# A change to a kernel

A Trainium2 kernel in raw Bass. Each change is traced through the code before it is run; then its result is given, and at the end why.

## The inputs

The reference program's inputs, by name, type and shape:

~~~text
dense_ctx: float32 [2048, 16]
ids: int32 [2048, 32]
tbl_0: float32 [12500, 64]
tbl_1: float32 [12500, 64]
tbl_2: float32 [12500, 64]
tbl_3: float32 [1250, 64]
tbl_4: float32 [12500, 64]
tbl_5: float32 [12500, 64]
tbl_6: float32 [12500, 64]
tbl_7: float32 [125000, 64]
tbl_8: float32 [12500, 64]
tbl_9: float32 [1250, 64]
tbl_10: float32 [1000, 64]
tbl_11: float32 [1000, 64]
tbl_12: float32 [1250, 64]
tbl_13: float32 [1000, 64]
tbl_14: float32 [1250, 64]
tbl_15: float32 [1250, 64]
tbl_16: float32 [1250, 64]
tbl_17: float32 [12500, 64]
tbl_18: float32 [1000, 64]
tbl_19: float32 [12500, 64]
tbl_20: float32 [12500, 64]
tbl_21: float32 [125000, 64]
tbl_22: float32 [1000, 64]
tbl_23: float32 [1250, 64]
tbl_24: float32 [1000, 64]
tbl_25: float32 [1250, 64]
tbl_26: float32 [1000, 64]
tbl_27: float32 [1000, 64]
tbl_28: float32 [12500, 64]
tbl_29: float32 [12500, 64]
tbl_30: float32 [1000, 64]
tbl_31: float32 [12500, 64]
W_top1: float32 [512, 512]
b_top1: float32 [512]
W_top2: float32 [512, 256]
b_top2: float32 [256]
W_top3: float32 [256, 1]
~~~

## The kernel

This version passes the check below.

~~~python
from contextlib import ExitStack
from itertools import count
import numpy as np
import concourse.bass as bass
from concourse import mybir
BATCH, FIELDS, DIM, DENSE = 2048, 32, 64, 16
HIDDEN1, HIDDEN2 = 512, 256
P = 128
TILES = 2
SUPER = TILES * P
SUPERS = BATCH // SUPER
HALF = FIELDS // 2
QUAD = P // FIELDS
QUADS = SUPER // QUAD
WARM_FIRST, WARM_NEXT, WARM_LAST = 40, 10, 32
BATCH_Q = 8
GRAM_BATCHES = QUADS // BATCH_Q
GROUP_F = 4
GROUPS = FIELDS // GROUP_F
CHUNKS = HALF // QUAD
OT1, OT2 = HIDDEN1 // P, HIDDEN2 // P
VOCAB = [12500, 12500, 12500, 1250, 12500, 12500, 12500, 125000, 12500, 1250, 1000, 1000, 1250, 1000, 1250, 1250,
         1250, 12500, 1000, 12500, 12500, 125000, 1000, 1250, 1000, 1250, 1000, 1000, 12500, 12500, 1000, 12500]
LOOKED_UP = sorted(range(FIELDS), key=lambda f: (VOCAB[f], f))[:14]
GATHERED = [f for f in range(FIELDS) if f not in LOOKED_UP]
SLOT_FIELD = LOOKED_UP + GATHERED
UNITS = len(LOOKED_UP)
FIRST_UNITS = 12
GATHERED_FIRST = [sum(slot >= FIRST_UNITS for slot in range(g * GROUP_F, (g + 1) * GROUP_F)) for g in range(GROUPS)]
GATHERS_IN = [sum(slot >= UNITS for slot in range(g * GROUP_F, (g + 1) * GROUP_F)) for g in range(GROUPS)]
TP = 125
SPAN = [VOCAB[f] // TP for f in LOOKED_UP]
SPAN_MAX = max(SPAN)
assert max(VOCAB[f] for f in LOOKED_UP) < 2048
SPAN_AT = [sum(SPAN[:u]) for u in range(UNITS + 1)]
PARTS = 3
RING = 4
PIECES = [(0, 3), (3, 6), (6, 9), (9, UNITS)]
assert all(SPAN[a] == SPAN[b - 1] for a, b in PIECES)
PIECE_OF = [p for p, (a, b) in enumerate(PIECES) for _ in range(a, b)]
TURN_UNITS = [[]] + [[u] for u in range(GROUPS - 1)]
GRAM_UNITS = [[7, 8], [9, 10], [11, 12], [13]]
assert [u for units in TURN_UNITS + GRAM_UNITS for u in units] == list(range(UNITS))
GRAM_UNITS += [[]] * (GRAM_BATCHES - len(GRAM_UNITS))
READY_MADE = 3
assert READY_MADE < RING and READY_MADE <= PIECES[0][1] and not any(GRAM_UNITS[GRAM_BATCHES - READY_MADE + 1:])
CONVERT_BEFORE = range(GRAM_BATCHES - len(PIECES), GRAM_BATCHES)
assert not any(GRAM_UNITS[CONVERT_BEFORE[0] + 2:])
SP_MOVES = 10
PAUSE = 384
MOVES = [(i, jq) for i in range(QUAD) for jq in range(QUAD)]
LAYER1_BEFORE, LAYER2_BEFORE, LAYER3_BEFORE = (4, 5), 6, 7
EMPTY = 2 * GROUPS
GRAM_EMPTY = 2
Y_EMPTY = 2
def slot_meaning():
    pair = {}
    for a in range(FIELDS):
        for b in range(a + 1, FIELDS):
            pair[a, b] = len(pair)
    rows = np.zeros((P, CHUNKS), np.int64)
    second = np.zeros((FIELDS, HALF), np.int32)
    for n in range(FIELDS):
        for j in range(HALF):
            second[n, j] = j <= n if n < HALF else n - HALF < j
            other = HALF + j if second[n, j] else j
            if n == HALF + j:
                row = len(pair) + j
            else:
                row = pair[tuple(sorted((SLOT_FIELD[n], SLOT_FIELD[other])))]
            rows[(j // CHUNKS) * FIELDS + n, j % CHUNKS] = row
    assert sorted(rows.ravel()) == list(range(HIDDEN1))
    return rows, np.tile(second, (QUAD, QUAD))
def build(nc, ids, tables, dense, w1, b1, w2, b2, w3, identity, second, looked_ids, first_rows, out):
    fp32, i32, bf16, fp16 = mybir.dt.float32, mybir.dt.int32, mybir.dt.bfloat16, mybir.dt.float16
    ALU, ACT, AX = mybir.AluOpType, mybir.ActivationFunctionType, mybir.AxisListType
    ids_v = ids.rearrange("(s t p) f -> s p t f", t=TILES, p=P)
    ctx = ExitStack()
    with ctx:
        def sb(name, shape, dt):
            return ctx.enter_context(nc.sbuf_tensor(name, shape, dt))
        def ps(name, shape, dt):
            return ctx.enter_context(nc.psum_tensor(name, shape, dt))
        def sem(name):
            return ctx.enter_context(nc.semaphore(name))
        index = sb("index", [P, SUPERS, TILES, FIELDS], i32)
        rows = sb("rows", [P, 2, FIELDS, TILES, DIM], fp32)
        emb_t = sb("emb_t", [P, P, FIELDS], fp32)
        folded = sb("folded", [P, 2, QUAD, HALF, QUADS], fp32)
        pairs = sb("pairs", [P, 2, QUAD, CHUNKS, QUADS], fp32)
        h1 = sb("h1", [P, OT1, SUPER], fp32)
        h2 = sb("h2", [P, OT2, SUPER], fp32)
        y = sb("y", [1, BATCH], fp32)
        pause = sb("pause", [P, PAUSE], fp32)
        w1_sb = sb("w1_sb", [P, CHUNKS, HIDDEN1], fp32)
        w2_sb = sb("w2_sb", [P, OT1, HIDDEN2], fp32)
        w3_sb = sb("w3_sb", [P, OT2], fp32)
        b1_sb = sb("b1_sb", [P, OT1], fp32)
        b2_sb = sb("b2_sb", [P, OT2], fp32)
        ident_sb = sb("ident_sb", [P, P], fp32)
        second_sb = sb("second_sb", [P, QUAD * HALF], i32)
        split_sb = sb("split_sb", [TP, SPAN_AT[-1], PARTS, DIM], bf16)
        first_sb = sb("first_sb", [TP, len(PIECES)], fp32)
        ids32 = sb("ids32", [TP, UNITS, SUPER], i32)
        place = sb("place", [TP, UNITS, SUPER], fp16)
        onehot = sb("onehot", [TP, RING, SPAN_MAX, SUPER], bf16)
        spare = [emb_t[0:TP].rearrange("p b f -> p (b f)"), folded[0:TP, 1].rearrange("p i j q -> p (i j q)"),
                 folded[0:TP, 0].rearrange("p i j q -> p (i j q)")]
        per_spare = (UNITS + 2) // 3
        whole = [spare[u // per_spare][:, (SPAN_AT[u] - SPAN_AT[u - u % per_spare]) * DIM:
                                       (SPAN_AT[u + 1] - SPAN_AT[u - u % per_spare]) * DIM] for u in range(UNITS)]
        residue = [h1[0:TP].rearrange("p o b -> p (o b)"), pairs[0:TP, 0].rearrange("p i j q -> p (i j q)")]
        turn_ps = ps("turn_ps", [P, 2, GROUP_F, P], fp32)
        gram_ps = ps("gram_ps", [P, 2, TILES, BATCH_Q // TILES, 2, QUAD * HALF], fp32)
        mlp_ps = ps("mlp_ps", [P, 2, 2, SUPER], fp32)
        turn_bank = [mlp_ps[:, h].rearrange("p a b -> p (a b)").rearrange("p (k b) -> p k b", k=GROUP_F)
                     for h in range(2)] + [turn_ps[:, 0], turn_ps[:, 1]]
        first_index_loaded = sem("first_index_loaded")
        index_loaded = sem("index_loaded")
        rows_landed = [[sem(f"rows_landed_{p}_{g}") for g in range(GROUPS)] for p in range(2)]
        weights_loaded = sem("weights_loaded")
        ident_loaded = sem("ident_loaded")
        second_loaded = sem("second_loaded")
        turned = sem("turned")
        turned_drained = sem("turned_drained")
        turned_by_dve = sem("turned_by_dve")
        gram_ready = sem("gram_ready")
        first_copied = sem("first_copied")
        second_copied = sem("second_copied")
        pairs_moved = sem("pairs_moved")
        moved_by_pool = sem("moved_by_pool")
        dense_placed = [sem("dense_placed_even"), sem("dense_placed_odd")]
        layer1_ready = sem("layer1_ready")
        h1_ready = sem("h1_ready")
        layer2_ready = sem("layer2_ready")
        h2_ready = sem("h2_ready")
        layer3_ready = sem("layer3_ready")
        y_ready = sem("y_ready")
        y_stored = sem("y_stored")
        whole_loaded = [sem(f"whole_loaded_{u}") for u in range(UNITS)]
        first_loaded = sem("first_loaded")
        ids32_first = [sem(f"ids32_first_{p}") for p in range(len(PIECES))]
        ids32_loaded = sem("ids32_loaded")
        ids_converted = sem("ids_converted")
        high_split = sem("high_split")
        high_taken = sem("high_taken")
        middle_split = sem("middle_split")
        table_split = sem("table_split")
        onehot_ready = sem("onehot_ready")
        lookup_ready = sem("lookup_ready")
        looked_up = sem("looked_up")
        paused = sem("paused")
        folds_begun = sem("folds_begun")
        block = ctx.enter_context(nc.Block())
        ids_v = ids.rearrange("(s t p) f -> s p t f", t=TILES, p=P)
        WEIGHTS = 5
        def move_cells(engine, i, jq, parity):
            return engine.dma_start(pairs[FIELDS * jq:FIELDS * (jq + 1), parity, i],
                                    folded[FIELDS * i:FIELDS * (i + 1), parity, i, CHUNKS * jq:CHUNKS * (jq + 1), :])
        @block.sync
        def _(sp):
            sp.dma_start(index[:, 0], ids_v[0]).then_inc(first_index_loaded, 16)
            sp.dma_start(first_sb[:], first_rows).then_inc(first_loaded, 16)
            sp.dma_start(ident_sb[:], identity).then_inc(ident_loaded, 16)
            for u, f in enumerate(LOOKED_UP):
                sp.dma_start(whole[u], tables[f].rearrange("(p c) d -> p (c d)", p=TP)).then_inc(whole_loaded[u], 16)
                if u < len(PIECES):
                    us = slice(*PIECES[u])
                    sp.dma_start(ids32[:, us], looked_ids[0:1, us].to_broadcast([TP, PIECES[u][1] - PIECES[u][0], SUPER])
                                 ).then_inc(ids32_first[u], 16)
            sp.dma_start(index[:, 1:], ids_v[1:].rearrange("s p t f -> p s t f")).then_inc(index_loaded, 16)
            sp.dma_start(second_sb[:], second).then_inc(second_loaded, 16)
            for to, of in ((w1_sb, w1), (b1_sb, b1), (w2_sb, w2), (b2_sb, b2), (w3_sb, w3)):
                sp.dma_start(to[:], of).then_inc(weights_loaded, 16)
            def rearrange_pairs(s, parity, own=len(MOVES)):
                sp.wait_ge(second_copied, GRAM_EMPTY + GRAM_BATCHES * (s + 1))
                for i, jq in MOVES[:own]:
                    move_cells(sp, i, jq, parity).then_inc(pairs_moved, 16)
                sp.wait_ge(pairs_moved, 16 * (len(MOVES) * s + own))
                if own < len(MOVES):
                    sp.wait_ge(moved_by_pool, 16 * (len(MOVES) - own))
                for jj in range(CHUNKS):
                    sp.dma_start(pairs[HALF + jj:P:FIELDS + CHUNKS, parity, :, jj, :],
                                 dense[s].rearrange("(a b) (i q) -> b a i q", b=CHUNKS, i=QUAD)[jj]
                                 ).then_inc(dense_placed[parity], 16)
            def refill_ids32(s):
                sp.wait_ge(ids_converted, len(PIECES) * s)
                sp.dma_start(ids32[:], looked_ids[bass.ds(s, 1)].to_broadcast([TP, UNITS, SUPER])
                             ).then_inc(ids32_loaded, 16)
            refill_ids32(1)
            with sp.Fori(0, SUPERS // 2 - 1) as pair:
                refill_ids32(2 * pair + 2)
                rearrange_pairs(2 * pair, 0)
                refill_ids32(2 * pair + 3)
                rearrange_pairs(2 * pair + 1, 1)
            refill_ids32(SUPERS)
            rearrange_pairs(SUPERS - 2, 0)
            rearrange_pairs(SUPERS - 1, 1, own=SP_MOVES)
            sp.wait_ge(y_ready, Y_EMPTY + SUPERS)
            sp.dma_start(out.rearrange("b o -> o b"), y[:]).then_inc(y_stored, 16)
            sp.wait_ge(y_stored, 16)
        @block.gpsimd
        def _(pool):
            pauses = count()
            def gather(s, begin=UNITS):
                for slot in range(begin, FIELDS):
                    f = SLOT_FIELD[slot]
                    if s >= 2 and (slot == begin or slot % GROUP_F == 0):
                        pool.wait_ge(turned_drained, EMPTY + GROUPS * (s - 2) + slot // GROUP_F + 1)
                    for t in range(TILES):
                        nc.gpsimd.indirect_dma_start(
                            rows[:, s % 2, slot, t, :], None, tables[f][:, :],
                            bass.IndirectOffsetOnAxis(index[:, s, t, f:f + 1], 0),
                        ).then_inc(rows_landed[s % 2][slot // GROUP_F], 16)
                        before = next(pauses)
                        if before:
                            pool.wait_ge(paused, before)
                        nc.gpsimd.memset(pause[:], 0.0).then_inc(paused, 1)
            pool.wait_ge(first_index_loaded, 16)
            gather(0, begin=FIRST_UNITS)
            pool.wait_ge(index_loaded, 16)
            for s in range(1, SUPERS):
                gather(s)
            pool.wait_ge(second_copied, GRAM_EMPTY + GRAM_BATCHES * SUPERS)
            for i, jq in MOVES[SP_MOVES:]:
                move_cells(pool, i, jq, 1).then_inc(moved_by_pool, 16)
        @block.tensor
        def _(pe):
            def transpose_group(s, parity, turn, g, banks):
                if g == 0:
                    pe.wait_ge(looked_up, FIRST_UNITS + UNITS * s)
                if GATHERED_FIRST[g]:
                    more = (1 - parity) * (GATHERED_FIRST[g] - GATHERS_IN[g])
                    pe.wait_ge(rows_landed[parity][g], 16 * TILES * (GATHERS_IN[g] * (turn + 1) + more))
                if g == 1:
                    pe.wait_ge(y_ready, Y_EMPTY + s - 1)
                if g >= banks and banks == 2:
                    pe.wait_ge(turned_drained, EMPTY + GROUPS * s + g - 1)
                elif g >= banks:
                    if g % 2:
                        pe.wait_ge(turned_by_dve, (g - 1) // 2 - 1)
                    else:
                        pe.wait_ge(turned_drained, EMPTY + GROUPS * s + g // 2 - 1)
                for k in range(GROUP_F):
                    last = nc.tensor.transpose(turn_bank[g % banks][:, k, :],
                                               rows[:, parity, GROUP_F * g + k].rearrange("p t d -> p (t d)"), ident_sb[:])
                last.then_inc(turned, 1)
            def look_up(s, u, first=False):
                n = u if first else UNITS * s - (UNITS - FIRST_UNITS) + u
                if first or u >= FIRST_UNITS:
                    pe.wait_ge(table_split, u + 1)
                if u >= 2:
                    pe.wait_ge(looked_up, n - 1)
                pe.wait_ge(onehot_ready, n + 1)
                for t in range(TILES):
                    for c in range(SPAN[u]):
                        last = nc.tensor.matmul(
                            turn_ps[:, u % 2].rearrange("p k b -> p (k b)")[:, t * PARTS * DIM:(t + 1) * PARTS * DIM],
                            onehot[:, u % RING, c, P * t:P * (t + 1)],
                            split_sb[:, SPAN_AT[u] + c].rearrange("p a d -> p (a d)"),
                            start=(c == 0), stop=(c == SPAN[u] - 1))
                last.then_inc(lookup_ready, 1)
            def gram_batch(s, k):
                pe.wait_ge(second_copied, GRAM_EMPTY + GRAM_BATCHES * s + k - 1)
                for u in range(BATCH_Q):
                    quad = BATCH_Q * k + u
                    t, q = u % TILES, (BATCH_Q * k + u) // TILES
                    e = emb_t[DIM * t:DIM * (t + 1), QUAD * q:QUAD * (q + 1), :]
                    last = nc.tensor.matmul(gram_ps[:, k % 2, t, u // TILES].rearrange("p h ij -> p (h ij)"),
                                            e.rearrange("p b f -> p (b f)"),
                                            e.rearrange("p b (h j) -> p h b j", h=2),
                                            start=True, stop=True)
                last.then_inc(gram_ready, 1)
            def layer1_tile(s, o, parity, turn):
                if o == 0:
                    pe.wait_ge(dense_placed[parity], 16 * CHUNKS * (turn + 1))
                if o == OT1 // 2:
                    pe.wait_ge(y_ready, Y_EMPTY + s)
                for jj in range(CHUNKS):
                    last = nc.tensor.matmul(mlp_ps[:, o // 2, o % 2, :], w1_sb[:, jj, P * o:P * (o + 1)],
                                            pairs[:, parity, :, jj, :], start=(jj == 0), stop=(jj == CHUNKS - 1))
                if o % 2:
                    last.then_inc(layer1_ready, 1)
            def layer2(s):
                for o in range(OT2):
                    for k in range(OT1):
                        if o == 0 and k != 1:
                            pe.wait_ge(h1_ready, OT1 * s + max(k + 1, 2))
                        last = nc.tensor.matmul(mlp_ps[:, 0, o, :], w2_sb[:, k, P * o:P * (o + 1)], h1[:, k, :],
                                                start=(k == 0), stop=(k == OT1 - 1))
                last.then_inc(layer2_ready, 1)
            def layer3(s):
                for k in range(OT2):
                    pe.wait_ge(h2_ready, OT2 * s + k + 1)
                    last = nc.tensor.matmul(mlp_ps[0:1, 1, 0, :], w3_sb[:, k:k + 1], h2[:, k, :],
                                            start=(k == 0), stop=(k == OT2 - 1))
                last.then_inc(layer3_ready, 1)
            def stay_warm(products):
                for _ in range(products):
                    nc.tensor.transpose(gram_ps[:, 0, 0].rearrange("p u h ij -> p (u h ij)")[:, 0:P], ident_sb[:], ident_sb[:])
            def step(s, parity, turn, mlp=True, ahead=True):
                for g in range(GROUPS):
                    if ahead:
                        for u in TURN_UNITS[g]:
                            look_up(s + 1, u)
                    if not ahead and g == GROUPS - 1:
                        pe.wait_ge(second_copied, GRAM_EMPTY + GRAM_BATCHES * s)
                        stay_warm(WARM_LAST)
                    transpose_group(s, parity, turn, g, 2 if ahead else 4)
                if not ahead:
                    stay_warm(WARM_NEXT)
                for k in range(GRAM_BATCHES):
                    if ahead:
                        for u in GRAM_UNITS[k]:
                            look_up(s + 1, u)
                    if k == 0:
                        if ahead:
                            pe.wait_ge(turned_drained, EMPTY + GROUPS * (s + 1))
                        else:
                            pe.wait_ge(turned_drained, EMPTY + GROUPS * s + GROUPS // 2)
                            pe.wait_ge(turned_by_dve, GROUPS // 2)
                    if mlp and k in LAYER1_BEFORE:
                        for o in range(OT1 // 2):
                            layer1_tile(s - 1, OT1 // 2 * LAYER1_BEFORE.index(k) + o, 1 - parity, turn - 1 + parity)
                    if mlp and k == LAYER2_BEFORE:
                        layer2(s - 1)
                    if mlp and k == LAYER3_BEFORE:
                        layer3(s - 1)
                    gram_batch(s, k)
            pe.wait_ge(ident_loaded, 16)
            for u in range(FIRST_UNITS):
                stay_warm(WARM_FIRST if u == 0 else WARM_NEXT)
                look_up(0, u, first=True)
            step(0, 0, 0, mlp=False)
            pe.wait_ge(weights_loaded, 16 * WEIGHTS)
            with pe.Fori(0, SUPERS // 2 - 1) as pair:
                step(2 * pair + 1, 1, pair)
                step(2 * pair + 2, 0, pair + 1)
            step(SUPERS - 1, 1, SUPERS // 2 - 1, mlp=False, ahead=False)
            for s in (SUPERS - 2, SUPERS - 1):
                for o in range(OT1):
                    layer1_tile(s, o, s % 2, s // 2)
                layer2(s)
                layer3(s)
        def drain_turned(engine, copy, done, s, g, banks):
            engine.wait_ge(turned, GROUPS * s + g + 1)
            copy(emb_t[:, :, GROUP_F * g:GROUP_F * (g + 1)],
                 turn_bank[g % banks].rearrange("p f b -> p b f")).then_inc(done, 1)
        def part(u, which):
            return split_sb[:, SPAN_AT[u]:SPAN_AT[u + 1], which, :]
        def table_rows(u, flat):
            return flat[:, 0:SPAN[u] * DIM].rearrange("p (c d) -> p c d", d=DIM)
        @block.scalar
        def _(act):
            act.sem_inc(turned_drained, EMPTY)
            def layer1_half(s, half):
                act.wait_ge(layer1_ready, 2 * s + half + 1)
                for o in (2 * half, 2 * half + 1):
                    nc.scalar.activation(h1[:, o, :], mlp_ps[:, half, o % 2, :], ACT.Relu,
                                         bias=b1_sb[:, o:o + 1]).then_inc(h1_ready, 1)
            def convert(s, piece, first=False):
                if first:
                    act.wait_ge(ids32_first[piece], 16)
                elif piece == 0:
                    act.wait_ge(ids32_loaded, 16 * s)
                us = slice(*PIECES[piece])
                nc.scalar.activation(place[:, us, :], ids32[:, us, :], ACT.Identity,
                                     bias=first_sb[:, piece:piece + 1]).then_inc(ids_converted, 1)
            def layer2_drain(s):
                act.wait_ge(layer2_ready, s + 1)
                for o in range(OT2):
                    nc.scalar.activation(h2[:, o, :], mlp_ps[:, 0, o, :], ACT.Relu,
                                         bias=b2_sb[:, o:o + 1]).then_inc(h2_ready, 1)
            def step(s, parity, mlp=True, ahead=True):
                for g in range(0, GROUPS, 1 if ahead else 2):
                    drain_turned(act, nc.scalar.copy, turned_drained, s, g, 2 if ahead else 4)
                for k in range(GRAM_BATCHES):
                    if mlp and k in LAYER1_BEFORE:
                        layer1_half(s - 1, LAYER1_BEFORE.index(k))
                    if mlp and k == LAYER2_BEFORE:
                        layer2_drain(s - 1)
                    if ahead and k in CONVERT_BEFORE:
                        convert(s + 2, CONVERT_BEFORE.index(k))
                    act.wait_ge(gram_ready, GRAM_BATCHES * s + k + 1)
                    nc.scalar.copy(folded[:, parity, :, :, BATCH_Q * k:BATCH_Q * (k + 1)].rearrange("p i j (q t) -> p (i j) q t", t=TILES),
                                   gram_ps[:, k % 2, :, :, 0, :].rearrange("p t q ij -> p ij q t")).then_inc(first_copied, 1)
            def high(u):
                act.wait_ge(whole_loaded[u], 16)
                nc.scalar.copy(part(u, 0), table_rows(u, whole[u])).then_inc(high_split, 1)
            def middle(u):
                act.wait_ge(high_taken, u + 1)
                nc.scalar.copy(part(u, 1), table_rows(u, residue[u % 2])).then_inc(middle_split, 1)
            act.wait_ge(first_loaded, 16)
            convert(0, 0, first=True)
            high(0)
            high(1)
            for piece in range(1, len(PIECES)):
                convert(0, piece, first=True)
            for u in range(UNITS):
                middle(u)
                if u + 2 < UNITS:
                    high(u + 2)
            act.wait_ge(onehot_ready, FIRST_UNITS)
            for piece in range(len(PIECES)):
                convert(1, piece)
            step(0, 0, mlp=False)
            act.wait_ge(weights_loaded, 16 * WEIGHTS)
            with act.Fori(0, SUPERS // 2 - 1) as pair:
                step(2 * pair + 1, 1)
                step(2 * pair + 2, 0)
            step(SUPERS - 1, 1, mlp=False, ahead=False)
            for s in (SUPERS - 2, SUPERS - 1):
                layer1_half(s, 0)
                layer1_half(s, 1)
                layer2_drain(s)
        @block.vector
        def _(dve):
            dve.sem_inc(second_copied, GRAM_EMPTY)
            dve.sem_inc(y_ready, Y_EMPTY)
            def layer3_drain(s):
                dve.wait_ge(layer3_ready, s + 1)
                nc.vector.tensor_copy(y[:, bass.ds(s * SUPER, SUPER)].rearrange("o (t q i) -> o i q t", i=QUAD, t=TILES),
                                      mlp_ps[0:1, 1, 0, :].rearrange("o (i q t) -> o i q t", i=QUAD, t=TILES)).then_inc(y_ready, 1)
            def make_onehot(s, u):
                dve.wait_ge(ids_converted, len(PIECES) * s + PIECE_OF[u] + 1)
                for c in range(SPAN[u]):
                    last = nc.vector.tensor_scalar(onehot[:, u % RING, c, :], place[:, u, :],
                                                   float(c), None, ALU.is_equal)
                last.then_inc(onehot_ready, 1)
            def add_parts(s, u, parity, first=False):
                dve.wait_ge(lookup_ready, (u if first else UNITS * s - (UNITS - FIRST_UNITS) + u) + 1)
                nc.vector.reduce_sum(
                    rows[:, parity, u, :, :],
                    turn_ps[:, u % 2].rearrange("p k b -> p (k b)")[:, 0:TILES * PARTS * DIM]
                    .rearrange("p (t a d) -> p t d a", t=TILES, a=PARTS), AX.X).then_inc(looked_up, 1)
            def follow(s, units, parity):
                for u in units:
                    add_parts(s, u, parity)
                    if u + READY_MADE < UNITS:
                        make_onehot(s, u + READY_MADE)
            def step(s, parity, mlp=True, ahead=True):
                if not ahead:
                    for g in range(1, GROUPS, 2):
                        drain_turned(dve, nc.vector.tensor_copy, turned_by_dve, s, g, 4)
                if ahead:
                    for g in range(GROUPS):
                        follow(s + 1, TURN_UNITS[g], 1 - parity)
                for k in range(GRAM_BATCHES):
                    if ahead:
                        follow(s + 1, GRAM_UNITS[k], 1 - parity)
                        if k >= GRAM_BATCHES - READY_MADE:
                            make_onehot(s + 2, k - (GRAM_BATCHES - READY_MADE))
                    if mlp and k == LAYER3_BEFORE:
                        layer3_drain(s - 1)
                    dve.wait_ge(first_copied, GRAM_BATCHES * s + k + 1)
                    dve.sem_inc(folds_begun, 1)
                    nc.vector.copy_predicated(
                        folded[:, parity, :, :, BATCH_Q * k:BATCH_Q * (k + 1)].rearrange("p i j (q t) -> p (i j) q t", t=TILES),
                        second_sb[:].unsqueeze(2).unsqueeze(2).to_broadcast([P, QUAD * HALF, BATCH_Q // TILES, TILES]),
                        gram_ps[:, k % 2, :, :, 1, :].rearrange("p t q ij -> p ij q t")).then_inc(second_copied, 1)
            def take_high(u):
                if u >= 2:
                    dve.wait_ge(table_split, u - 1)
                dve.wait_ge(high_split, u + 1)
                nc.vector.tensor_tensor(table_rows(u, residue[u % 2]), table_rows(u, whole[u]), part(u, 0),
                                        ALU.subtract).then_inc(high_taken, 1)
            def low(u):
                dve.wait_ge(middle_split, u + 1)
                nc.vector.tensor_tensor(part(u, 2), table_rows(u, residue[u % 2]), part(u, 1),
                                        ALU.subtract).then_inc(table_split, 1)
            take_high(0)
            for u in range(UNITS):
                if RING <= u < FIRST_UNITS:
                    add_parts(0, u - RING, 0, first=True)
                if u < FIRST_UNITS:
                    make_onehot(0, u)
                if u + 1 < UNITS:
                    take_high(u + 1)
                low(u)
            for u in range(FIRST_UNITS - RING, FIRST_UNITS):
                add_parts(0, u, 0, first=True)
            for u in range(READY_MADE):
                make_onehot(1, u)
            dve.wait_ge(second_loaded, 16)
            step(0, 0, mlp=False)
            with dve.Fori(0, SUPERS // 2 - 1) as pair:
                step(2 * pair + 1, 1)
                step(2 * pair + 2, 0)
            step(SUPERS - 1, 1, mlp=False, ahead=False)
            layer3_drain(SUPERS - 2)
            layer3_drain(SUPERS - 1)
def kernel(**inputs):
    import concourse.bacc as bacc
    from concourse.bass_utils import run_bass_kernel_spmd
    nc = bacc.Bacc("TRN2", target_bir_lowering=False, num_devices=1)
    arrays = {}
    def given(name, a):
        a = np.ascontiguousarray(a)
        arrays[name] = a
        return nc.dram_tensor(name, a.shape, mybir.dt.from_np(a.dtype), kind="ExternalInput").ap()
    rows, second = slot_meaning()
    x = {k: np.asarray(v) for k, v in inputs.items()}
    ids = given("ids", x["ids"])
    tables = [given(f"tbl_{f}", x[f"tbl_{f}"]) for f in range(FIELDS)]
    dense = given("dense", x["dense_ctx"].reshape(SUPERS, TILES, P // QUAD, QUAD, DENSE).transpose(0, 4, 3, 2, 1)
                  .reshape(SUPERS, DENSE, SUPER))
    w1 = given("w1", x["W_top1"][rows])
    b1 = given("b1", x["b_top1"].reshape(OT1, P).T)
    w2 = given("w2", x["W_top2"].reshape(OT1, P, HIDDEN2).transpose(1, 0, 2))
    b2 = given("b2", x["b_top2"].reshape(OT2, P).T)
    w3 = given("w3", x["W_top3"].reshape(OT2, P).T)
    identity = given("identity", np.eye(P, dtype=np.float32))
    second = given("second", second)
    looked_ids = x["ids"][:, LOOKED_UP].reshape(SUPERS, SUPER, UNITS).transpose(0, 2, 1)
    looked_ids = given("looked_ids", np.concatenate([looked_ids, looked_ids[-1:]]))
    first_rows = given("first_rows", np.stack([-SPAN[a] * np.arange(TP, dtype=np.float32) for a, _ in PIECES], axis=1))
    out = nc.dram_tensor("out", (BATCH, 1), mybir.dt.float32, kind="ExternalOutput").ap()
    build(nc, ids, tables, dense, w1, b1, w2, b2, w3, identity, second, looked_ids, first_rows, out)
    return run_bass_kernel_spmd(nc, [arrays], core_ids=[0]).results[0]["out"]
~~~

## The check

Each version is built for the chip and then run in the instruction-level simulator with its race detector on. The run must end, and the outputs must be finite and agree with the reference within bounds. A version can fail by a data race, a semaphore race, a deadlock, NaN or inf, wrong values, a read of memory that it has not written, or a refusal by the build. The simulator fills memory that was never written with NaN and refuses most reads of bytes that still belong to an earlier tile.

## Change 1, to the kernel above

~~~diff
--- before.py
+++ after.py
@@ -31,21 +31,20 @@
 TP = 125
 SPAN = [VOCAB[f] // TP for f in LOOKED_UP]
 SPAN_MAX = max(SPAN)
+SPANS = sorted(set(SPAN))
+CODE_AT = {span: sum(SPANS[:n]) for n, span in enumerate(SPANS)}
 assert max(VOCAB[f] for f in LOOKED_UP) < 2048
 SPAN_AT = [sum(SPAN[:u]) for u in range(UNITS + 1)]
 PARTS = 3
 RING = 4
-PIECES = [(0, 3), (3, 6), (6, 9), (9, UNITS)]
-assert all(SPAN[a] == SPAN[b - 1] for a, b in PIECES)
-PIECE_OF = [p for p, (a, b) in enumerate(PIECES) for _ in range(a, b)]
+FIRST_PIECES = [(0, 4), (4, UNITS)]
+PIECE_OF = [p for p, (a, b) in enumerate(FIRST_PIECES) for _ in range(a, b)]
 TURN_UNITS = [[]] + [[u] for u in range(GROUPS - 1)]
 GRAM_UNITS = [[7, 8], [9, 10], [11, 12], [13]]
 assert [u for units in TURN_UNITS + GRAM_UNITS for u in units] == list(range(UNITS))
 GRAM_UNITS += [[]] * (GRAM_BATCHES - len(GRAM_UNITS))
 READY_MADE = 3
-assert READY_MADE < RING and READY_MADE <= PIECES[0][1] and not any(GRAM_UNITS[GRAM_BATCHES - READY_MADE + 1:])
-CONVERT_BEFORE = range(GRAM_BATCHES - len(PIECES), GRAM_BATCHES)
-assert not any(GRAM_UNITS[CONVERT_BEFORE[0] + 2:])
+assert READY_MADE < RING and READY_MADE <= UNITS and not any(GRAM_UNITS[GRAM_BATCHES - READY_MADE + 1:])
 SP_MOVES = 10
 PAUSE = 384
 MOVES = [(i, jq) for i in range(QUAD) for jq in range(QUAD)]
@@ -71,7 +70,7 @@
             rows[(j // CHUNKS) * FIELDS + n, j % CHUNKS] = row
     assert sorted(rows.ravel()) == list(range(HIDDEN1))
     return rows, np.tile(second, (QUAD, QUAD))
-def build(nc, ids, tables, dense, w1, b1, w2, b2, w3, identity, second, looked_ids, first_rows, out):
+def build(nc, ids, tables, dense, w1, b1, w2, b2, w3, identity, second, looked_ids, codes, out):
     fp32, i32, bf16, fp16 = mybir.dt.float32, mybir.dt.int32, mybir.dt.bfloat16, mybir.dt.float16
     ALU, ACT, AX = mybir.AluOpType, mybir.ActivationFunctionType, mybir.AxisListType
     ids_v = ids.rearrange("(s t p) f -> s p t f", t=TILES, p=P)
@@ -100,9 +99,11 @@
         ident_sb = sb("ident_sb", [P, P], fp32)
         second_sb = sb("second_sb", [P, QUAD * HALF], i32)
         split_sb = sb("split_sb", [TP, SPAN_AT[-1], PARTS, DIM], bf16)
-        first_sb = sb("first_sb", [TP, len(PIECES)], fp32)
-        ids32 = sb("ids32", [TP, UNITS, SUPER], i32)
-        place = sb("place", [TP, UNITS, SUPER], fp16)
+        codes_sb = sb("codes_sb", [TP, sum(SPANS)], fp32)
+        whole_ids = sb("whole_ids", [P, UNITS * BATCH // P], i32)
+        half_ids = sb("half_ids", [P, UNITS * BATCH // P], fp16)
+        place = sb("place", [TP, 2, UNITS, SUPER], fp16)
+        scratch = nc.dram_tensor("ids_scratch", (SUPERS, UNITS, SUPER), fp16)
         onehot = sb("onehot", [TP, RING, SPAN_MAX, SUPER], bf16)
         spare = [emb_t[0:TP].rearrange("p b f -> p (b f)"), folded[0:TP, 1].rearrange("p i j q -> p (i j q)"),
                  folded[0:TP, 0].rearrange("p i j q -> p (i j q)")]
@@ -138,10 +139,12 @@
         y_ready = sem("y_ready")
         y_stored = sem("y_stored")
         whole_loaded = [sem(f"whole_loaded_{u}") for u in range(UNITS)]
-        first_loaded = sem("first_loaded")
-        ids32_first = [sem(f"ids32_first_{p}") for p in range(len(PIECES))]
-        ids32_loaded = sem("ids32_loaded")
-        ids_converted = sem("ids_converted")
+        codes_loaded = sem("codes_loaded")
+        whole_ids_loaded = sem("whole_ids_loaded")
+        ids_halved = sem("ids_halved")
+        scratch_stored = sem("scratch_stored")
+        place_first = [sem(f"place_first_{p}") for p in range(len(FIRST_PIECES))]
+        place_loaded = sem("place_loaded")
         high_split = sem("high_split")
         high_taken = sem("high_taken")
         middle_split = sem("middle_split")
@@ -160,14 +163,11 @@
         @block.sync
         def _(sp):
             sp.dma_start(index[:, 0], ids_v[0]).then_inc(first_index_loaded, 16)
-            sp.dma_start(first_sb[:], first_rows).then_inc(first_loaded, 16)
+            sp.dma_start(whole_ids[:], looked_ids).then_inc(whole_ids_loaded, 16)
+            sp.dma_start(codes_sb[:], codes).then_inc(codes_loaded, 16)
             sp.dma_start(ident_sb[:], identity).then_inc(ident_loaded, 16)
             for u, f in enumerate(LOOKED_UP):
                 sp.dma_start(whole[u], tables[f].rearrange("(p c) d -> p (c d)", p=TP)).then_inc(whole_loaded[u], 16)
-                if u < len(PIECES):
-                    us = slice(*PIECES[u])
-                    sp.dma_start(ids32[:, us], looked_ids[0:1, us].to_broadcast([TP, PIECES[u][1] - PIECES[u][0], SUPER])
-                                 ).then_inc(ids32_first[u], 16)
             sp.dma_start(index[:, 1:], ids_v[1:].rearrange("s p t f -> p s t f")).then_inc(index_loaded, 16)
             sp.dma_start(second_sb[:], second).then_inc(second_loaded, 16)
             for to, of in ((w1_sb, w1), (b1_sb, b1), (w2_sb, w2), (b2_sb, b2), (w3_sb, w3)):
@@ -183,17 +183,18 @@
                     sp.dma_start(pairs[HALF + jj:P:FIELDS + CHUNKS, parity, :, jj, :],
                                  dense[s].rearrange("(a b) (i q) -> b a i q", b=CHUNKS, i=QUAD)[jj]
                                  ).then_inc(dense_placed[parity], 16)
-            def refill_ids32(s):
-                sp.wait_ge(ids_converted, len(PIECES) * s)
-                sp.dma_start(ids32[:], looked_ids[bass.ds(s, 1)].to_broadcast([TP, UNITS, SUPER])
-                             ).then_inc(ids32_loaded, 16)
-            refill_ids32(1)
+            def refill_place(s, parity, of):
+                sp.wait_ge(onehot_ready, FIRST_UNITS + UNITS * (s - 2))
+                sp.dma_start(place[:, parity], scratch.ap()[bass.ds(of, 1)].to_broadcast([TP, UNITS, SUPER])
+                             ).then_inc(place_loaded, 16)
+            sp.wait_ge(scratch_stored, 16)
+            sp.dma_start(place[:, 1], scratch.ap()[1:2].to_broadcast([TP, UNITS, SUPER])).then_inc(place_loaded, 16)
             with sp.Fori(0, SUPERS // 2 - 1) as pair:
-                refill_ids32(2 * pair + 2)
+                refill_place(2 * pair + 2, 0, 2 * pair + 2)
                 rearrange_pairs(2 * pair, 0)
-                refill_ids32(2 * pair + 3)
+                refill_place(2 * pair + 3, 1, 2 * pair + 3)
                 rearrange_pairs(2 * pair + 1, 1)
-            refill_ids32(SUPERS)
+            refill_place(SUPERS, 0, SUPERS - 1)
             rearrange_pairs(SUPERS - 2, 0)
             rearrange_pairs(SUPERS - 1, 1, own=SP_MOVES)
             sp.wait_ge(y_ready, Y_EMPTY + SUPERS)
@@ -358,14 +359,6 @@
                 for o in (2 * half, 2 * half + 1):
                     nc.scalar.activation(h1[:, o, :], mlp_ps[:, half, o % 2, :], ACT.Relu,
                                          bias=b1_sb[:, o:o + 1]).then_inc(h1_ready, 1)
-            def convert(s, piece, first=False):
-                if first:
-                    act.wait_ge(ids32_first[piece], 16)
-                elif piece == 0:
-                    act.wait_ge(ids32_loaded, 16 * s)
-                us = slice(*PIECES[piece])
-                nc.scalar.activation(place[:, us, :], ids32[:, us, :], ACT.Identity,
-                                     bias=first_sb[:, piece:piece + 1]).then_inc(ids_converted, 1)
             def layer2_drain(s):
                 act.wait_ge(layer2_ready, s + 1)
                 for o in range(OT2):
@@ -379,8 +372,6 @@
                         layer1_half(s - 1, LAYER1_BEFORE.index(k))
                     if mlp and k == LAYER2_BEFORE:
                         layer2_drain(s - 1)
-                    if ahead and k in CONVERT_BEFORE:
-                        convert(s + 2, CONVERT_BEFORE.index(k))
                     act.wait_ge(gram_ready, GRAM_BATCHES * s + k + 1)
                     nc.scalar.copy(folded[:, parity, :, :, BATCH_Q * k:BATCH_Q * (k + 1)].rearrange("p i j (q t) -> p (i j) q t", t=TILES),
                                    gram_ps[:, k % 2, :, :, 0, :].rearrange("p t q ij -> p ij q t")).then_inc(first_copied, 1)
@@ -390,19 +381,21 @@
             def middle(u):
                 act.wait_ge(high_taken, u + 1)
                 nc.scalar.copy(part(u, 1), table_rows(u, residue[u % 2])).then_inc(middle_split, 1)
-            act.wait_ge(first_loaded, 16)
-            convert(0, 0, first=True)
+            act.wait_ge(whole_ids_loaded, 16)
+            nc.scalar.copy(half_ids[:], whole_ids[:]).then_inc(ids_halved, 1)
+            act.wait_ge(ids_halved, 1)
+            act.dma_start(scratch.ap().rearrange("s u q -> (s u q)").rearrange("(p a) -> p a", p=P), half_ids[:]
+                          ).then_inc(scratch_stored, 16)
+            act.wait_ge(scratch_stored, 16)
+            for piece, (a, b) in enumerate(FIRST_PIECES):
+                act.dma_start(place[:, 0, a:b], scratch.ap()[0:1, a:b].to_broadcast([TP, b - a, SUPER])
+                              ).then_inc(place_first[piece], 16)
             high(0)
             high(1)
-            for piece in range(1, len(PIECES)):
-                convert(0, piece, first=True)
             for u in range(UNITS):
                 middle(u)
                 if u + 2 < UNITS:
                     high(u + 2)
-            act.wait_ge(onehot_ready, FIRST_UNITS)
-            for piece in range(len(PIECES)):
-                convert(1, piece)
             step(0, 0, mlp=False)
             act.wait_ge(weights_loaded, 16 * WEIGHTS)
             with act.Fori(0, SUPERS // 2 - 1) as pair:
@@ -421,11 +414,15 @@
                 dve.wait_ge(layer3_ready, s + 1)
                 nc.vector.tensor_copy(y[:, bass.ds(s * SUPER, SUPER)].rearrange("o (t q i) -> o i q t", i=QUAD, t=TILES),
                                       mlp_ps[0:1, 1, 0, :].rearrange("o (i q t) -> o i q t", i=QUAD, t=TILES)).then_inc(y_ready, 1)
-            def make_onehot(s, u):
-                dve.wait_ge(ids_converted, len(PIECES) * s + PIECE_OF[u] + 1)
+            def make_onehot(s, u, parity, first=False):
+                if first:
+                    dve.wait_ge(place_first[PIECE_OF[u]], 16)
+                elif u == 0:
+                    dve.wait_ge(place_loaded, 16 * s)
                 for c in range(SPAN[u]):
-                    last = nc.vector.tensor_scalar(onehot[:, u % RING, c, :], place[:, u, :],
-                                                   float(c), None, ALU.is_equal)
+                    code = CODE_AT[SPAN[u]] + c
+                    last = nc.vector.tensor_scalar(onehot[:, u % RING, c, :], place[:, parity, u, :],
+                                                   codes_sb[:, code:code + 1], None, ALU.is_equal)
                 last.then_inc(onehot_ready, 1)
             def add_parts(s, u, parity, first=False):
                 dve.wait_ge(lookup_ready, (u if first else UNITS * s - (UNITS - FIRST_UNITS) + u) + 1)
@@ -437,7 +434,7 @@
                 for u in units:
                     add_parts(s, u, parity)
                     if u + READY_MADE < UNITS:
-                        make_onehot(s, u + READY_MADE)
+                        make_onehot(s, u + READY_MADE, parity)
             def step(s, parity, mlp=True, ahead=True):
                 if not ahead:
                     for g in range(1, GROUPS, 2):
@@ -449,7 +446,7 @@
                     if ahead:
                         follow(s + 1, GRAM_UNITS[k], 1 - parity)
                         if k >= GRAM_BATCHES - READY_MADE:
-                            make_onehot(s + 2, k - (GRAM_BATCHES - READY_MADE))
+                            make_onehot(s + 2, k - (GRAM_BATCHES - READY_MADE), parity)
                     if mlp and k == LAYER3_BEFORE:
                         layer3_drain(s - 1)
                     dve.wait_ge(first_copied, GRAM_BATCHES * s + k + 1)
@@ -468,19 +465,20 @@
                 dve.wait_ge(middle_split, u + 1)
                 nc.vector.tensor_tensor(part(u, 2), table_rows(u, residue[u % 2]), part(u, 1),
                                         ALU.subtract).then_inc(table_split, 1)
+            dve.wait_ge(codes_loaded, 16)
             take_high(0)
             for u in range(UNITS):
                 if RING <= u < FIRST_UNITS:
                     add_parts(0, u - RING, 0, first=True)
                 if u < FIRST_UNITS:
-                    make_onehot(0, u)
+                    make_onehot(0, u, 0, first=True)
                 if u + 1 < UNITS:
                     take_high(u + 1)
                 low(u)
             for u in range(FIRST_UNITS - RING, FIRST_UNITS):
                 add_parts(0, u, 0, first=True)
             for u in range(READY_MADE):
-                make_onehot(1, u)
+                make_onehot(1, u, 1)
             dve.wait_ge(second_loaded, 16)
             step(0, 0, mlp=False)
             with dve.Fori(0, SUPERS // 2 - 1) as pair:
@@ -511,9 +509,10 @@
     w3 = given("w3", x["W_top3"].reshape(OT2, P).T)
     identity = given("identity", np.eye(P, dtype=np.float32))
     second = given("second", second)
-    looked_ids = x["ids"][:, LOOKED_UP].reshape(SUPERS, SUPER, UNITS).transpose(0, 2, 1)
-    looked_ids = given("looked_ids", np.concatenate([looked_ids, looked_ids[-1:]]))
-    first_rows = given("first_rows", np.stack([-SPAN[a] * np.arange(TP, dtype=np.float32) for a, _ in PIECES], axis=1))
+    looked_ids = given("looked_ids", x["ids"][:, LOOKED_UP].reshape(SUPERS, SUPER, UNITS).transpose(0, 2, 1)
+                       .reshape(P, UNITS * BATCH // P))
+    codes = given("codes", np.concatenate([span * np.arange(TP)[:, None] + np.arange(span) for span in SPANS], axis=1)
+                  .astype(np.float32))
     out = nc.dram_tensor("out", (BATCH, 1), mybir.dt.float32, kind="ExternalOutput").ap()
-    build(nc, ids, tables, dense, w1, b1, w2, b2, w3, identity, second, looked_ids, first_rows, out)
+    build(nc, ids, tables, dense, w1, b1, w2, b2, w3, identity, second, looked_ids, codes, out)
     return run_bass_kernel_spmd(nc, [arrays], core_ids=[0]).results[0]["out"]
~~~

### Trace

1. The diff, in order.
 - Constants: `PIECES` and `CONVERT_BEFORE` go. `FIRST_PIECES`, `SPANS` and `CODE_AT` come.
 - Buffers: `first_sb` and `ids32` go. `codes_sb`, `whole_ids`, `half_ids`, a second half of `place` and DRAM `scratch` come.
 - Semaphores: `ids_converted` and the `ids32` ones go. `ids_halved`, `scratch_stored`, `place_first`, `place_loaded` and others come.
 - Sync: `refill_ids32` becomes `refill_place`, and `place[:, 1]` gets its own first load.
 - Scalar: `convert` goes. A cast, a store to scratch and two loads of `place[:, 0]` come.
 - Vector: `make_onehot` compares raw ids with `codes_sb` and waits on `place_first` or `place_loaded`.
 - Host: `looked_ids` is flattened and `codes` is built.

2. Space. `ids32` gives back 14*256*4 = 14336 bytes per partition. `place` grows from 7168 to 14336, `whole_ids` adds 14*2048/128*4 = 896, `half_ids` 448, and the codes 72 against 16. The total falls.

3. Values. Row r = span*p + c sits at partition p, column c, because tables load as "(p c) d -> p (c d)". The code for span 8 starts at column 0 and for span 10 at column 8, and holds span*p + c. Ids are below 2048, so fp16 holds them exactly. `whole_ids` is the flat (s u q) order cut into 128 rows of 224, and `scratch` receives the same flat order. The comparison selects the same element as before. The scalar is a `[125, 1]` fp32 operand; the Trainium skill's VectorE page allows such an operand at its own dtype beside a tensor of another dtype.

4. Does anybody read scratch before it is written? Scalar waits `whole_ids_loaded` 16, casts, waits `ids_halved` 1, stores, and waits `scratch_stored` 16 before its loads. Sync waits `scratch_stored` 16 too. All sixteen increments come from one DMA, so both waits mean the whole store. The DMAs do not cast: fp16 on both sides, which suits a scalar or sync queue. Closed.

5. Can a refill overwrite ids still being compared? Supers contribute 12, 14, 14, ... to `onehot_ready`. `refill_place(2, 0, 2)` waits 12 + 0, the end of super 0. `refill_place(3, 1, 3)` waits 26, the end of super 1. `refill_place(8, 0, 7)` waits 12 + 14*6 = 96, the end of super 6. Each overwrites the half whose reader has finished. The parity passed for `make_onehot(s + 2, ...)` is that of s, the same as of s+2, and `follow(s + 1, ..., 1 - parity)` also matches. The data accesses close.

6. Removed waits. Scalar lost `act.wait_ge(onehot_ready, FIRST_UNITS)` before `step(0, 0)`. Does its drain into `emb_t` still follow the reads of the tables there? The drain needs `turned` 1. The transpose needs `looked_up` 12, and the last `add_parts(0, 11, 0, first=True)` on vector follows every `low(u)`. The semaphore chain covers those reads. The `onehot` ring still has `add_parts` four units behind, so it is unchanged.

7. What identifies a completed load on `place_loaded`? The waiter is `dve.wait_ge(place_loaded, 16 * s)`, only at u == 0, with s = 1, 2, ..., 8. The loads are numbered 1 to 8, giving a total of 128, so the last wait is reachable. The question is whether load s+1 can be in flight while the wait for 16*s is pending.

8. Loads 2 and 3. Load 3 is issued after `rearrange_pairs(0, 0)`, which waits `second_copied` 2 + 8, the end of step 0. On vector, `make_onehot(2, 0, 0)` with its wait for 32 sits at k = 5 of step 0, before the last fold at k = 7. So load 3 follows the wait for 32. Last trip: load 8 follows `rearrange_pairs(5, 1)`, hence step 5's folds, while the wait for 112 is at k = 5 of step 5. Both close.

9. First trip, loads 1 and 2. Sync issues `sp.dma_start(place[:, 1], ...)` with +16 and then, at pair 0, `refill_place(2, 0, 2)`, whose only wait is `onehot_ready` 12. No `rearrange_pairs` lies between them. Those twelve one-hots use `make_onehot(0, u, 0, first=True)`, which waits only on `place_first`, filled by scalar's queue. None of them waits on `place_loaded`. So nothing makes load 1 complete before load 2 is issued.

10. Does vector pass `wait_ge(place_loaded, 16)` before load 2 is issued? `make_onehot(1, 0, 1)` comes after the twelfth one-hot, `low(13)` and four `add_parts`. The twelfth increment already releases sync, so load 2 may be issued first. Both DMAs can then add to `place_loaded` while vector waits for 16.

11. Does the shared sync queue order them? The Trainium skill's DMA page says completion is not FIFO per issuing engine, and that two in-flight DMAs sharing one semaphore can fill each other's count. Destinations have 125 partitions, and by that page an engine count must divide 125, so at most 5 engines can serve one. On HWDGE the remaining 11 increments are written at once. Load 2's 11 plus 5 or more from load 1 reach 16 with no completion of load 1 implied: load 1 alone posts 11 early. Vector could then read `place[:, 1]` unlanded.

12. Did the old code have a link here? `refill_ids32(2)` waited `ids_converted` 8, which includes `convert(1, 0)`, itself behind `ids32_loaded` 16. That link went with `convert`. In time, load 1 will probably land long before the twelfth one-hot, so values may come out right; the missing order remains whatever the timing. `dense_placed` is split into even and odd although both are issued from sync, the discipline that `place_loaded` lacks.

13. Weighing: values, space, scratch order and buffer reuse close. The one open place is the wait for 16 on `place_loaded`, which increments of loads 1 and 2 can both meet, present on every schedule as an unordered pair. The unlanded read behind it depends on timing. The forecast is a semaphore race reported at the first `place_loaded` wait.

Verdict before the run: it fails with a semaphore race (chance of passing: 20 in 100).

### Result

The version failed with a semaphore race.

~~~text
SemaphoreRace: DVE (I-4297) waits for semaphore $158 place_loaded >= 16, which can be met by SP (I-78) (incremented it to 16) and also by SP (I-97) (incremented it to 32): on hardware the wait may pass after either.
~~~

## Trying a fix

Steps 9 to 11 found this fault: I-78 is load 1 into `place[:, 1]`, I-97 is `refill_place(2, 0, 2)`, and I-4297 is the vector wait for 16 in `make_onehot(1, 0, 1)`. Load 2 must be issued after load 1's full count.

~~~diff
--- before.py
+++ after.py
@@ -190,4 +190,5 @@
             sp.wait_ge(scratch_stored, 16)
             sp.dma_start(place[:, 1], scratch.ap()[1:2].to_broadcast([TP, UNITS, SUPER])).then_inc(place_loaded, 16)
+            sp.wait_ge(place_loaded, 16)
             with sp.Fori(0, SUPERS // 2 - 1) as pair:
                 refill_place(2 * pair + 2, 0, 2 * pair + 2)
~~~

The new sync wait puts load 2's increments after the sixteen that vector counts, so only load 1 can meet 16. It cannot deadlock: load 1 needs only `scratch_stored`, which scalar's early store supplies. Loads 3 to 8 each follow folds behind the previous vector wait, and load 8 leaves the total at 128. No buffer or semaphore is added. The remaining risk is a second fault hidden behind the first report. Chance of passing: 90 in 100.

The patched version passed the check.

The run confirms that the added wait orders load 2's increments after the sixteen that vector counts, and that no second fault was hidden; the patched version was not run on a chip. The patch cures the fault and gives up any overlap of loads 1 and 2. "Load 2 must be issued after load 1's full count" is too strong: with a semaphore of its own for load 1, and the later counts lowered by 16, that overlap could stay.

## Why change 1 failed

For a wait for at least a count, an uncounted increment is safe when it is ordered after the wait or after the increments that the wait counted. Load 2's had neither order. The message states the race, and the Trainium skill's DMA page gives the reason: two DMAs in flight on one semaphore can fill each other's count. Before the change `ids_converted` gave the order. A chip could read `place[:, 1]` unlanded; not run, and load 1 has much time to land.

The trace in hindsight. The cause was reached, and steps 9 and 10 decided it.

Recounted and holding: eight loads giving 128, refill waits of 12, 26 and 96, `second_copied` 10 before load 3, waits of 32 and 112 at k = 5, and the old link through `ids_converted` 8.

The first result settles that the checker objects to the first `place_loaded` wait. The patched version keeps all eight loads on one semaphore, so its pass also bears out the orders closed in step 8. The engine count of 5 in step 11 and the unlanded read on a chip are not run.

To carry over. When a change replaces a compute stage that waited on each DMA with a direct load, check that the issue of the next DMA on the same semaphore is ordered after the consumer's wait for the previous one, or after the previous one's full count, the first trip included.
